# A change to a kernel

A Trainium2 kernel in raw Bass. Each change is traced through the code before it is run; then its result is given, and at the end why.

## The inputs

From the reference program:

~~~python
kernel_name = 'mk_seq_preln_d1_jaxref_r4_5ad24f'
_drawn_inputs = setup_inputs
def setup_inputs(seed: int=0):
    np.random.seed(seed)
    _w = jnp.asarray
    def _L0_attn_setup():
        import jax, jax.numpy as jnp
        import numpy as np
        EMB = 256
        HEADS = 16
        key = jax.random.key(seed)
        ks = jax.random.split(key, 6)
        s = 1.0 / np.sqrt(EMB)
        x = jax.random.normal(ks[0], (2, 512, EMB), dtype=jnp.float32)
        Wk = jax.random.normal(ks[1], (EMB, EMB), dtype=jnp.float32) * s
        Wq = jax.random.normal(ks[2], (EMB, EMB), dtype=jnp.float32) * s
        Wv = jax.random.normal(ks[3], (EMB, EMB), dtype=jnp.float32) * s
        Wo = jax.random.normal(ks[4], (EMB, EMB), dtype=jnp.float32) * s
        bo = jax.random.normal(ks[5], (EMB,), dtype=jnp.float32) * s
        return {'x': x, 'Wk': Wk, 'Wq': Wq, 'Wv': Wv, 'Wo': Wo, 'bo': bo}
    _L0_attn_in = _L0_attn_setup()
    def _L0_ffn_setup():
        import jax, jax.numpy as jnp
        import numpy as np
        B, T, D = (4, 512, 256)
        H, DH, E, SEL = (8, 64, 5, 2)
        def _topk_mask(logits, k):
            _, idx = jax.lax.top_k(logits, k)
            return jnp.sum(jax.nn.one_hot(idx, logits.shape[-1], dtype=logits.dtype), axis=-2)
        key = jax.random.key(seed)
        ks = jax.random.split(key, 7)
        s = 0.02
        x = jax.random.normal(ks[0], (B, T, D), dtype=jnp.float32)
        Wq = jax.random.normal(ks[1], (D, H * DH), dtype=jnp.float32) * s
        Wk = jax.random.normal(ks[2], (D, H * DH), dtype=jnp.float32) * s
        Ws = jax.random.normal(ks[3], (D, H * E), dtype=jnp.float32) * s
        Wd = jax.random.normal(ks[4], (D, H * E), dtype=jnp.float32) * s
        Wv = jax.random.normal(ks[5], (E, D, DH), dtype=jnp.float32) * s
        Wo = jax.random.normal(ks[6], (E, DH, D), dtype=jnp.float32) * s
        return {'x': x, 'Wq': Wq, 'Wk': Wk, 'Ws': Ws, 'Wd': Wd, 'Wv': Wv, 'Wo': Wo}
    _L0_ffn_in = _L0_ffn_setup()
    _d = {'L0_attn_x': _L0_attn_in['x'], 'L0_attn_Wk': _L0_attn_in['Wk'], 'L0_attn_Wq': _L0_attn_in['Wq'], 'L0_attn_Wv': _L0_attn_in['Wv'], 'L0_attn_Wo': _L0_attn_in['Wo'], 'L0_attn_bo': _L0_attn_in['bo'], 'L0_ffn_Wq': _L0_ffn_in['Wq'], 'L0_ffn_Wk': _L0_ffn_in['Wk'], 'L0_ffn_Ws': _L0_ffn_in['Ws'], 'L0_ffn_Wd': _L0_ffn_in['Wd'], 'L0_ffn_Wv': _L0_ffn_in['Wv'], 'L0_ffn_Wo': _L0_ffn_in['Wo']}
    _x0 = _d['L0_attn_x']
    _d['L0_attn_x'] = jax.random.normal(jax.random.fold_in(jax.random.key(seed), 1), (32, 512, 256), dtype=_x0.dtype)
    del _x0
    return _d
def setup_inputs(seed=0):
    import zlib
    import numpy as np
    out = dict(_drawn_inputs(seed))
    spreads = {}
    factors = {'L0_attn_Wk': 2.908,
     'L0_attn_Wq': 2.859,
     'L0_ffn_Wq': 8.0,
     'L0_ffn_Wk': 8.0,
     'L0_ffn_Ws': 6.204,
     'L0_ffn_Wd': 5.668,
     'L0_ffn_Wv': 2.857,
     'L0_ffn_Wo': 2.765}
    for name, (base, spread) in spreads.items():
        noise = np.random.default_rng([zlib.crc32(name.encode()), seed]).standard_normal(out[name].shape)
        drawn = base * np.exp(spread * noise) if base else spread * noise
        out[name] = jnp.asarray(drawn.astype(out[name].dtype))
    for name, factor in factors.items():
        out[name] = (out[name] * factor).astype(out[name].dtype)
    return out
~~~

## The kernel

This version passes the check below. Parts that the changes do not touch are left out, as marked.

~~~python
from contextlib import ExitStack
import numpy as np
import concourse.bass as bass
from concourse import mybir
NB, T, D = 32, 512, 256
F32, BF, F32R = mybir.dt.float32, mybir.dt.bfloat16, mybir.dt.float32r
ALU, ACT, AX = mybir.AluOpType, mybir.ActivationFunctionType, mybir.AxisListType
A_FROM, E_FROM, V_FROM = 0, 6, 7
F_FROM, X_FROM, U_FROM = 30, 35, 36
MIX, MIX_MORE = (33, 37, 40, 43), (34, 38, 42, 43)
PERIOD, FIRST, BEYOND = 16, -20, 64
SPLIT = -4
PLACE = {
    "front": [(28, 1), (29, 1), (32, 1), (33, 1), (34, 2), (37, 1), (40, 1), (40, 2)],
    "tx": [(-16, 2), (-15, 2)],
    "tn": [(26, 2), (26, 2)],
    "pj": [(-14, 1), (-13, 1), (-12, 1), (-11, 2)],
    "v": [(-12, 2), (-7, 2)],
    "wo": [(23, 0), (23, 1)],
    "gates": [(29, 2), (30, 1), (30, 2), (31, 1)],
    "fo": [(57, 1), (58, 1), (59, 1), (60, 2)],
    "tu": [(54, 1), (54, 1), (54, 2)],
# ... lines 23 to 28 left out
HOLD = {"mx": 0.5, "fmx": 0.5}
# ... lines 30 to 41 left out
BANK = banks()
THREE = ((0, 0), (1, 0), (0, 1))
class Waits:
    def __init__(self, e):
        self.e, self.seen = e, {}
    def wait_ge(self, sem, value):
        if value > self.seen.get(sem, 0):
            self.e.wait_ge(sem, value)
            self.seen[sem] = value
class Count(dict):
    def __missing__(self, key):
        return 0
    def up(self, key):
        self[key] += 1
        return self[key]
def program(nc, t):
    nb = t["nb"]
    ctx = ExitStack()
    with ctx:
        def sb(name, shape, dt=F32):
            return ctx.enter_context(nc.sbuf_tensor("s_" + name, shape, dt))
        def sem(name):
            return ctx.enter_context(nc.semaphore("m_" + name))
        def dram(name, shape, dt):
            return nc.dram_tensor("w_" + name, shape, dt, kind="Internal").ap()
# ... lines 67 to 89 left out
        ks = sb("ks", [128, 8, 512], F32R)
        v32 = sb("v32", [128, 2, 4, 16, 17])
        mxa = sb("mxa", [128, 2, 16])
        mrow = sb("mrow", [16, 128], F32R)
        pa = sb("pa", [128, 3, 1024])
        t1 = sb("t1", [128, 512])
        rca = sb("rca", [128, 16])
        comb = sb("comb", [128, 512])
        ont = sb("ont", [128, 2, 512])
        xf = sb("xf", [128, 2, 2, 512], F32R)
        xg = sb("xg", [128, 4, 400])
        base = sb("base", [128, 64, 5])
        cmp = sb("cmp", [128, 4, 64, 4], BF)
        rank = sb("rank", [128, 64, 5])
        mask = sb("mask", [128, 2, 4, 2, 8, 5])
        sg = sb("sg", [128, 4, 8, 5])
        wvx = sb("wvx", [128, 4, 8, 5])
        vh = sb("vh", [128, 4, 4, 64])
        ff = sb("ff", [128, 3, 2, 512])
        fh = sb("fh", [128, 2, 2, 512], F32R)
        mxf = sb("mxf", [128, 2, 8])
# ... lines 111 to 117 left out
        w2 = sb("w2", [128, 4, 2, 5])
        pu = sb("pu", [128, 640])
        uu = sb("uu", [128, 4, 320])
        ut = sb("ut", [128, 3, 512])
        ots = sb("ots", [128, 4, 128])
        pmax = ctx.enter_context(nc.psum_tensor("pmax", [128, 1024], F32))
        pexp = ctx.enter_context(nc.psum_tensor("pexp", [128, 1024], F32))
        oa = ctx.enter_context(nc.psum_tensor("oa", [128, 512], F32))
        of = ctx.enter_context(nc.psum_tensor("of", [128, 512], F32))
        bank = [ctx.enter_context(nc.psum_tensor(f"bank{i}", [128, 512], F32)) for i in range(2)]
        parts = dram("parts", [2, 2, 2, 2, 128, 512], F32)
        rows_a = dram("rows_a", [2, 16, 128], F32)
        rows_f = dram("rows_f", [2, 8, 128], F32)
        m = {n: sem(n) for n in (
            "w_ident w_wq w_wk w_wv w_wo w_bo w_fq w_fk w_fg w_fo x xr0 xr1 xr2 out pw pi0 pi1 mw mr fw fr "
            "tpx tpn pj am mt av ae apv wo fg fj fm ft fe fpv sm tro trs tu fo "
            "whi xt hi ml vev exa na nf xf xg sgx fhi ff mfr exf osb ssb ots ut "
            "wlo xfl v vea nma vef nmf lo mxa ta comb ont resa mask cmp sgr mxf w2 resf init "
            "ginit rsa rsf xb fv sum um ua ranked wvx").split()}
        def at(q, r):
            d = q - r
            return d // PERIOD if d % PERIOD == 0 and 0 <= d < PERIOD * nb else None
        def within(q, first, n):
            for k in range(n):
                if (b := at(q, first + k)) is not None:
                    return b, k
            return None, 0
        def due(q, s, name, i):
            r, slot = PLACE[name][i]
            return at(q, r) if slot == s else None
        def spot(name, i):
            r, slot = PLACE[name][i]
            return r + slot // 2
        def rows(b):
            return xa[:, b % 3, :, :]
        triples = range(FIRST, PERIOD * (nb - 1) + BEYOND)
        def sync_program(e):
            w = Waits(e)
            def load(b):
                if b:
                    w.wait_ge(m["tpx"], 2 * b)
                if b >= 3:
                    w.wait_ge(m["tpn"], 2 * (b - 2))
                e.dma_start(xn[:, :, :], t["x"][b].rearrange("(c p) n -> p c n", p=128)).then_inc(m["x"], 16)
            def load_again(b):
                if b >= 3:
                    w.wait_ge(m["out"], 16 * (b - 2))
                e.dma_start(rows(b), t["x"][b].rearrange("(c p) n -> p c n", p=128)).then_inc(m[f"xr{b % 3}"], 16)
            def store(b):
                w.wait_ge(m["resf"], 4 * (b + 1))
                if b:
                    w.wait_ge(m["out"], 16 * b)
                e.dma_start(t["out"][b].rearrange("(c p) n -> p c n", p=128), rows(b)).then_inc(m["out"], 16)
            def parts_out(b, k4):
                k = 4 * b + k4
                c, z = divmod(k4, 2)
                w.wait_ge(m["lo"], k + 1)
                if k:
                    w.wait_ge(m["pw"], 16 * k)
                if b >= 2:
                    w.wait_ge(m[f"pi{c}"], 128 * (b - 1))
                e.dma_start(parts[b % 2, c, z].rearrange("s p n -> p s n"),
                            pt[:, :, :].bitcast(F32)).then_inc(m["pw"], 16)
            def parts_in(b, c, z):
                w.wait_ge(m["pw"], 16 * (4 * b + 2 * c + z + 1))
                w.wait_ge(m["init"], 1)
                if b:
                    w.wait_ge(m["ae"], 32 * (b - 1) + 16 * c + 16)
                src = parts[b % 2, c, z].rearrange("s (d i g) n -> g (s d) i n", i=4, g=2)
                dst = (qs, ks)[z]
                for g in range(2):
                    both, high = ((0, 32), (16, 0))[z]
                    e.dma_start(dst[64 * g + both:64 * g + both + 32, 4 * c:4 * c + 4, :].bitcast(F32),
                                src[g]).then_inc(m[f"pi{c}"], 16)
                    e.dma_start(dst[64 * g + high:64 * g + high + 16, 4 * c:4 * c + 4, :].bitcast(F32),
                                src[g, 0:16]).then_inc(m[f"pi{c}"], 16)
            def maxima_out(b, j):
                k = 4 * b + j
                w.wait_ge(m["ml"], k + 1)
                if k:
                    w.wait_ge(m["mw"], 16 * k)
                if k >= 2:
                    w.wait_ge(m["mr"], 32 * (k - 1))
                e.dma_start(rows_a[k % 2], mrow[:, :].bitcast(F32)).then_inc(m["mw"], 16)
# ... lines 202 to 212 left out
            def expert_maxima_out(b, p):
                pair = 4 * b + p
                w.wait_ge(m["mfr"], pair + 1)
                if pair:
                    w.wait_ge(m["fw"], 16 * pair)
                if pair >= 2:
                    w.wait_ge(m["fr"], 32 * (pair - 1))
                e.dma_start(rows_f[pair % 2], frow[:, :].bitcast(F32)).then_inc(m["fw"], 16)
# ... lines 221 to 231 left out
            for q in triples:
# ... lines 233 to 248 left out
                for j in range(4):
                    if (b := at(q, spot("mx", j))) is not None:
                        maxima_out(b, j)
                for p in range(4):
                    if (b := at(q, spot("fmx", p))) is not None:
                        expert_maxima_out(b, p)
                if (b := at(q, -2)) is not None:
                    parts_in(b, 0, 0)
                    parts_in(b, 0, 1)
                if (b := at(q, 6)) is not None:
                    parts_in(b, 1, 0)
                    parts_in(b, 1, 1)
                for j in range(4):
                    if (b := at(q, spot("mx", j))) is not None:
                        maxima_in(b, j)
                for p in range(4):
                    if (b := at(q, spot("fmx", p))) is not None:
                        expert_maxima_in(b, p)
                for k4 in range(4):
                    if (b := at(q, spot("pj", k4))) is not None:
                        parts_out(b, k4)
                if (b := at(q, 63)) is not None:
                    store(b)
                if (b := at(q, 16)) is not None:
                    load_again(b)
                if q > FIRST and (b := at(q, -20)) is not None:
                    load(b)
            for name in m:
                if name.startswith("w_"):
                    w.wait_ge(m[name], 32 if name == "w_fo" else 16)
            w.wait_ge(m["x"], 16 * nb)
            for i in range(3):
                if i < nb:
                    w.wait_ge(m[f"xr{i}"], 16 * len(range(i, nb, 3)))
            w.wait_ge(m["pw"], 16 * 4 * nb)
            w.wait_ge(m["pi0"], 128 * nb)
            w.wait_ge(m["pi1"], 128 * nb)
            w.wait_ge(m["mw"], 16 * 4 * nb)
            w.wait_ge(m["mr"], 32 * 4 * nb)
            w.wait_ge(m["fw"], 16 * 4 * nb)
            w.wait_ge(m["fr"], 32 * 4 * nb)
            w.wait_ge(m["out"], 16 * nb)
        def tensor_program(e):
            w = Waits(e)
            free = {}
            def take(place, *gone):
                for name, value in free.get(place, ()):
                    w.wait_ge(m[name], value)
                free[place] = gone
                return bank[place] if place in (0, 1) else (pmax if place == "max" else pexp)
            def transpose_x(b, f):
                w.wait_ge(m["w_ident"], 16)
                w.wait_ge(m["na"], b + 1)
                bk = take(BANK["tx", f], ("xt", 2 * b + f + 1))
                for i in range(4):
                    r = e.transpose(bk[:, 128 * i:128 * i + 128], xn[:, i, 128 * f:128 * f + 128], ident[:, :])
                r.then_inc(m["tpx"], 1)
            def project(b, k4):
                c, z = divmod(k4, 2)
                w.wait_ge(m["w_wk" if z else "w_wq"], 16)
                w.wait_ge(m["xt"], 2 * (b + 1))
                bk = take(BANK["pj", k4], ("lo", 4 * b + k4 + 1))
                for f in range(2):
                    r = e.matmul(bk[:, :], (wq, wk)[z][:, f, 128 * c:128 * c + 128], xt[:, f, :],
                                 start=(f == 0), stop=(f == 1))
                r.then_inc(m["pj"], 1)
            def scores_max(b, i, qc):
                w.wait_ge(m[f"pi{i // 4}"], 128 * (b + 1))
                ps = take("max", ("mxa", 32 * b + 4 * i + qc + 1))
                for g in range(2):
                    r = e.matmul(ps[:, 512 * g:512 * g + 512], qs[64 * g:64 * g + 48, i, 128 * qc:128 * qc + 128],
                                 ks[64 * g:64 * g + 48, i, :], start=True, stop=True)
                r.then_inc(m["am"], 1)
            def transpose_max(b, j):
                w.wait_ge(m["mxa"], 32 * b + 8 * j + 8)
                bk = take(BANK["mx", j], ("ml", 4 * b + j + 1))
                e.transpose(bk[0:16, 0:128], mxa[:, (4 * b + j) % 2, :], ident[:, :]).then_inc(m["mt"], 1)
            def values(b, i2):
                w.wait_ge(m["w_wv"], 16)
                w.wait_ge(m["xt"], 2 * (b + 1))
                bk = take(BANK["v", i2], ("vev", 2 * b + i2 + 1))
                for i in range(2):
                    for f in range(2):
                        tc = 2 * i2 + i
                        r = e.matmul(bk[:, 256 * i:256 * i + 256], xt[:, f, 128 * tc:128 * tc + 128], wv[:, f, :],
                                     start=(f == 0), stop=(f == 1))
                r.then_inc(m["av"], 1)
            def scores_exp(b, j, kc, y):
                i = 2 * j + y
                w.wait_ge(m["init"], 1)
                w.wait_ge(m["mr"], 32 * (4 * b + j + 1))
                ps = take("exp", ("exa", 32 * b + 8 * j + 2 * kc + y + 1))
                for g in range(2):
                    r = e.matmul(ps[:, 512 * g:512 * g + 512], ks[64 * g:64 * g + 49, i, 128 * kc:128 * kc + 128],
                                 qs[64 * g:64 * g + 49, i, :], start=True, stop=True)
                r.then_inc(m["ae"], 1)
            def attend(b, j, kc):
                step = 32 * b + 8 * j + 2 * kc
                w.wait_ge(m["exa"], step + 2)
                w.wait_ge(m["vev"], 2 * b + kc // 2 + 1)
                w.wait_ge(m["ginit"], 1)
                w.wait_ge(m["init"], 1)
                if kc == 0 and 4 * b + j:
                    w.wait_ge(m["ta"], 4 * b + j)
                for h in range(4):
                    r = e.matmul(oa[32 * h:32 * h + 17, :], v32[:, b % 2, kc, 4 * j + h, :],
                                 pa[:, (step + h // 2) % 3, 512 * (h % 2):512 * (h % 2) + 512],
                                 start=(kc == 0), stop=(kc == 3))
                r.then_inc(m["apv"], 1)
            def out_project(b, i2):
                w.wait_ge(m["w_wo"], 16)
                w.wait_ge(m["ont"], 2 * (b + 1))
                bk = take(BANK["wo", i2], ("resa", 2 * b + i2 + 1))
                for i in range(2):
                    for f in range(2):
                        tc = 2 * i2 + i
                        r = e.matmul(bk[:, 256 * i:256 * i + 256], ont[:, f, 128 * tc:128 * tc + 128], wo[:, f, :],
                                     start=(f == 0), stop=(f == 1))
                r.then_inc(m["wo"], 1)
            def transpose_n(b, f):
                w.wait_ge(m["nf"], b + 1)
                bk = take(BANK["tn", f], ("xfl", 2 * b + f + 1))
                for i in range(4):
                    r = e.transpose(bk[:, 128 * i:128 * i + 128], xn[:, i, 128 * f:128 * f + 128], ident[:, :])
                r.then_inc(m["tpn"], 1)
            def gates(b, i):
                w.wait_ge(m["wlo"], 3)
                w.wait_ge(m["xfl"], 2 * (b + 1))
                bk = take(BANK["gates", i], ("cmp", 4 * b + i + 1))
                for n, (x, y) in enumerate(THREE):
                    for f in range(2):
                        r = e.matmul(bk[:, 0:400], xf[:, x, f, 128 * i:128 * i + 128], fg[:, y, f, :],
                                     start=(n + f == 0), stop=(n + f == 3))
                r.then_inc(m["fg"], 1)
            def front(b, k8):
                p, z = divmod(k8, 2)
                w.wait_ge(m["wlo"], 3)
                w.wait_ge(m["xfl"], 2 * (b + 1))
                bk = take(BANK["front", k8], ("ff", 8 * b + k8 + 1))
                for n, (x, y) in enumerate(THREE):
                    for f in range(2):
                        r = e.matmul(bk[:, :], (fq, fk)[z][:, y, f, 128 * p:128 * p + 128], xf[:, x, f, :],
                                     start=(n + f == 0), stop=(n + f == 3))
                r.then_inc(m["fj"], 1)
            def expert_max(b, p, qc):
                pair, B = 4 * b + p, p % 2
                w.wait_ge(m["fhi"], 2 * pair + 2)
                ps = take("max", ("mxf", 4 * pair + qc + 1))
                for u in range(2):
                    r = e.matmul(ps[:, 512 * u:512 * u + 512], fh[64 * u:64 * u + 64, B, 0, 128 * qc:128 * qc + 128],
                                 fh[64 * u:64 * u + 64, B, 1, :], start=True, stop=True)
                r.then_inc(m["fm"], 1)
            def transpose_expert_max(b, p):
                pair = 4 * b + p
                w.wait_ge(m["mxf"], 4 * pair + 4)
                bk = take(BANK["fmx", p], ("mfr", pair + 1))
                e.transpose(bk[0:8, 0:128], mxf[:, pair % 2, :], ident[:, :]).then_inc(m["ft"], 1)
            def expert_exp(b, p, kc):
                pair = 4 * b + p
                w.wait_ge(m["ff"], 2 * pair + 2)
                w.wait_ge(m["init"], 1)
                w.wait_ge(m["fr"], 32 * (pair + 1))
                ps = take("exp", ("exf", 4 * pair + kc + 1))
# ... lines 412 to 416 left out
                                 shift[64 * u:64 * u + 64, pair % 2, :], start=False, stop=True)
                r.then_inc(m["fe"], 1)
            def expert_attend(b, p, kc):
                pair = 4 * b + p
                step = 4 * pair + kc
                w.wait_ge(m["exf"], step + 1)
                w.wait_ge(m["fv"], 9 * (pair + 1))
                if kc == 0 and pair:
                    w.wait_ge(m["osb"], pair)
                for u in range(2):
                    for c in range(2):
                        r = e.matmul(of[64 * u + 32 * c:64 * u + 32 * c + 32, :],
                                     vh[:, kc, 2 * (p % 2) + u, 32 * c:32 * c + 32],
                                     pf[:, step % 3, 512 * u:512 * u + 512], start=(kc == 0), stop=(kc == 3))
                r.then_inc(m["fpv"], 1)
            def expert_sums(b, p):
                pair = 4 * b + p
                w.wait_ge(m["sum"], 4 * (pair + 1))
                w.wait_ge(m["exf"], 4 * pair + 4)
                w.wait_ge(m["init"], 1)
                bk = take(BANK["sums", p], ("ssb", pair + 1))
                for a in range(2):
# ... lines 439 to 444 left out
            def transpose_outputs(b, p):
                pair = 4 * b + p
                w.wait_ge(m["osb"], pair + 1)
                bk = take(BANK["tro", p], ("ots", pair + 1))
                for i in range(4):
                    r = e.transpose(bk[:, 128 * i:128 * i + 128], osb[:, 128 * i:128 * i + 128], ident[:, :])
                r.then_inc(m["tro"], 1)
            def transpose_sums(b, p):
                pair = 4 * b + p
                w.wait_ge(m["ssb"], pair + 1)
                bk = take(BANK["trs", p], ("w2", pair + 1))
                for i in range(4):
                    r = e.transpose(bk[:, 128 * i:128 * i + 128], ssb[:, 128 * i:128 * i + 128], ident[:, :])
                r.then_inc(m["trs"], 1)
            def transpose_u(b, k3):
                mm = (128, 128, 64)[k3]
                w.wait_ge(m["ua"], 14 * (b + 1))
                w.wait_ge(m["um"], 16 * (b + 1))
                bk = take(BANK["tu", k3], ("ut", 3 * b + k3 + 1))
                for i in range(4):
                    r = e.transpose(bk[0:mm, 128 * i:128 * i + 128], uu[:, i, 128 * k3:128 * k3 + mm], ident[:, :])
                r.then_inc(m["tu"], 1)
            def expert_out(b, tc):
                w.wait_ge(m["w_fo"], 32)
                w.wait_ge(m["ut"], 3 * (b + 1))
                bk = take(BANK["fo", tc], ("resf", 4 * b + tc + 1))
                for k3, mm in enumerate((128, 128, 64)):
                    r = e.matmul(bk[:, 0:256], ut[0:mm, k3, 128 * tc:128 * tc + 128],
                                 fo[0:mm, k3, :], start=(k3 == 0), stop=(k3 == 2))
                r.then_inc(m["fo"], 1)
# ... lines 475 to 545 left out
        def scalar_program(e):
            w = Waits(e)
            def copy_xt(b, f):
                w.wait_ge(m["tpx"], 2 * b + f + 1)
                if b:
                    w.wait_ge(m["av"], 2 * b)
                    w.wait_ge(m["pj"], 4 * b)
                e.copy(xt[:, f, :], bank[BANK["tx", f]][:, :]).then_inc(m["xt"], 1)
            def high_part(b, k4):
                k = 4 * b + k4
                w.wait_ge(m["pj"], k + 1)
                if k:
                    w.wait_ge(m["pw"], 16 * k)
                e.copy(pt[:, 0, :], bank[BANK["pj", k4]][:, :]).then_inc(m["hi"], 1)
            def copy_max(b, j):
                k = 4 * b + j
                w.wait_ge(m["mt"], k + 1)
                if k:
                    w.wait_ge(m["mw"], 16 * k)
                e.copy(mrow[:, :], bank[BANK["mx", j]][0:16, 0:128]).then_inc(m["ml"], 1)
            def copy_v(b, i2):
                w.wait_ge(m["av"], 2 * b + i2 + 1)
                w.wait_ge(m["ginit"], 1)
                if b >= 2:
                    w.wait_ge(m["apv"], 16 * (b - 2) + 14 + 2 * i2)
                e.copy(v32[:, b % 2, 2 * i2:2 * i2 + 2, :, 0:16],
                       bank[BANK["v", i2]][:, :].rearrange("p (i h d) -> p i h d", i=2, h=16)
                       ).then_inc(m["vev"], 1)
            def exponential(b, j, kc, y):
                step = 32 * b + 8 * j + 2 * kc + y
                w.wait_ge(m["ae"], step + 1)
                if step >= 3:
                    w.wait_ge(m["apv"], (step - 3) // 2 + 1)
                e.activation(pa[:, step % 3, :], pexp[:, :], ACT.Exp, scale=0.0625).then_inc(m["exa"], 1)
            def normal(x, out, k):
                for i in range(4):
                    r = e.activation(out[:, i, :], x[:, i, :], ACT.Identity, bias=nm[:, k, i:i + 1],
                                     scale=rs[:, k, i:i + 1])
                return r
            def copy_xf(b, f):
                w.wait_ge(m["tpn"], 2 * b + f + 1)
                if b:
                    w.wait_ge(m["fj"], 8 * b)
                    w.wait_ge(m["fg"], 4 * b)
                e.copy(xf[:, 0, f, :], bank[BANK["tn", f]][:, :]).then_inc(m["xf"], 1)
            def copy_gates(b, i):
                w.wait_ge(m["fg"], 4 * b + i + 1)
                if b:
                    w.wait_ge(m["fv"], 36 * b)
                    w.wait_ge(m["mask"], b)
                e.copy(xg[:, i, :], bank[BANK["gates", i]][:, 0:400]).then_inc(m["xg"], 1)
            def sigmoid_exp(b):
                w.wait_ge(m["xg"], 4 * b + 4)
                if b:
                    w.wait_ge(m["wvx"], b)
                e.activation(sg[:, :, :, :].rearrange("p i h e -> p i (h e)"), xg[:, :, 320:360], ACT.Exp,
                             scale=-1.0).then_inc(m["sgx"], 1)
# ... lines 603 to 612 left out
            def copy_expert_max(b, p):
                pair = 4 * b + p
                w.wait_ge(m["ft"], pair + 1)
                if pair:
                    w.wait_ge(m["fw"], 16 * pair)
                e.copy(frow[:, :], bank[BANK["fmx", p]][0:8, 0:128]).then_inc(m["mfr"], 1)
            def expert_exponential(b, p, kc):
                step = 4 * (4 * b + p) + kc
                w.wait_ge(m["fe"], step + 1)
                if step >= 3:
                    old = step - 3
                    w.wait_ge(m["fpv"], old + 1)
                    if old % 4 == 3:
                        w.wait_ge(m["sm"], old // 4 + 1)
                    else:
                        w.wait_ge(m["sum"], 4 * (old // 4) + (4 if old % 4 == 2 else 2))
                e.activation(pf[:, step % 3, :], pexp[:, :], ACT.Exp, scale=0.125).then_inc(m["exf"], 1)
            def copy_out(b, p):
                pair = 4 * b + p
                w.wait_ge(m["fpv"], 4 * pair + 4)
                if pair:
                    w.wait_ge(m["tro"], pair)
                e.copy(osb[:, :], of[:, :]).then_inc(m["osb"], 1)
            def copy_sums(b, p):
                pair = 4 * b + p
                w.wait_ge(m["sm"], pair + 1)
                if pair:
                    w.wait_ge(m["trs"], pair)
                e.copy(ssb[:, :], bank[BANK["sums", p]][:, :]).then_inc(m["ssb"], 1)
            def copy_tokens(b, p):
                pair = 4 * b + p
                w.wait_ge(m["tro"], pair + 1)
                if pair:
                    w.wait_ge(m["um"], 4 * pair)
                e.copy(ots[:, :, :], bank[BANK["tro", p]][:, :].rearrange("p (i d) -> p i d", d=128)
                       ).then_inc(m["ots"], 1)
            def copy_u(b, k3):
                mm = (128, 128, 64)[k3]
                w.wait_ge(m["tu"], 3 * b + k3 + 1)
                if b:
                    w.wait_ge(m["fo"], 4 * b)
                e.copy(ut[0:mm, k3, :], bank[BANK["tu", k3]][0:mm, :]).then_inc(m["ut"], 1)
            def other(q, s):
                for j in range(4):
# ... lines 657 to 690 left out
            def weights():
                for i, (name, to, n) in enumerate((("w_fq", fq, 512), ("w_fk", fk, 512), ("w_fg", fg, 400))):
                    w.wait_ge(m[name], 16)
                    e.copy(to[:, 0, :, :], ff[:, i, :, 0:n]).then_inc(m["whi"], 1)
# ... lines 695 to 719 left out
        def vector_program(e):
            w, n = Waits(e), Count()
            def step(instruction):
                instruction.then_inc(m["v"], 1)
                return n.up("v")
            def initial():
                e.memset(oa[:, :], 0.0)
                e.memset(ones[:, :], 1.0)
                e.memset(shift[:, :, :].bitcast(F32), 0.0)
                for i in range(5):
                    e.memset(base[:, :, i:i + 1], float(i))
                for g in range(2):
                    e.memset(ks[64 * g + 32:64 * g + 64, :, :].bitcast(F32), 1.0)
                k = step(e.memset(sel[:, :].bitcast(F32), 0.0))
                w.wait_ge(m["v"], k)
                e.memset(sel[0:1, :].bitcast(F32), 1.0)
                e.memset(sel[64:65, :].bitcast(F32), 1.0).then_inc(m["init"], 1)
            def statistics(x, k, some):
                made = [step(e.bn_stats(st[:, k, i, :], x[:, i, :])) for i in some]
                for i, value in zip(some, made):
                    w.wait_ge(m["v"], value)
                    n["mv", k] = step(e.bn_aggr(mv[:, k, i, :], st[:, k, i, :]))
            def variance(k):
                w.wait_ge(m["v"], n["mv", k])
                return e.tensor_scalar_add(ve[:, k, :], mv[:, k, :, 1], 1e-5)
            def shift_rows(k):
                return e.scalar_tensor_tensor(nm[:, k, :], mv[:, k, :, 0], -1.0, rs[:, k, :], ALU.mult, ALU.mult)
            def low_part(b, k4):
                k = 4 * b + k4
                w.wait_ge(m["hi"], k + 1)
                e.tensor_tensor(pt[:, 1, :], bank[BANK["pj", k4]][:, :], pt[:, 0, :].bitcast(F32),
                                ALU.subtract).then_inc(m["lo"], 1)
            def row_max(b, i, qc):
                k = 4 * b + i // 2
                w.wait_ge(m["am"], 32 * b + 4 * i + qc + 1)
                if k >= 2:
                    w.wait_ge(m["mt"], k - 1)
                to = mxa[:, k % 2, :].rearrange("p (g n) -> p g n", g=2)
                place = 4 * (i % 2) + qc
                e.tensor_reduce(to[:, :, place:place + 1], pmax[:, :].rearrange("p (g n) -> p g n", g=2), AX.X, ALU.max,
                                negate=True).then_inc(m["mxa"], 1)
# ... lines 761 to 774 left out
            def turn(b, j):
                w.wait_ge(m["comb"], 4 * b + j + 1)
                if b:
                    w.wait_ge(m["wo"], 2 * b)
                e.transpose(ont[:, j // 2, :], comb[:, :]).then_inc(m["ont"], 1)
            def residual_first(b, i2):
                x = rows(b)
                w.wait_ge(m["wo"], 2 * b + i2 + 1)
                w.wait_ge(m["xb"], 4 * (b + 1))
                e.tensor_tensor(x[:, 2 * i2:2 * i2 + 2, :],
                                bank[BANK["wo", i2]][:, :].rearrange("p (i n) -> p i n", i=2),
                                x[:, 2 * i2:2 * i2 + 2, :], ALU.add).then_inc(m["resa"], 1)
# ... lines 787 to 796 left out
            def masks(b):
                w.wait_ge(m["ranked"], 9 * b + 9)
                if b >= 2:
                    w.wait_ge(m["w2"], 4 * (b - 1))
                e.tensor_scalar(mask[:, b % 2, :, :, :, :].rearrange("p i z h e -> p (i z h e)"),
                                rank[:, :, :].rearrange("p g e -> p (g e)"), 1.5, None,
                                ALU.is_lt).then_inc(m["mask"], 1)
            def sigmoid(b):
                w.wait_ge(m["sgx"], b + 1)
                k = step(e.tensor_scalar_add(sg[:, :, :, :], sg[:, :, :, :], 1.0))
                w.wait_ge(m["v"], k)
                e.reciprocal(sg[:, :, :, :], sg[:, :, :, :]).then_inc(m["sgr"], 1)
            def weights():
                for i, (to, n) in enumerate(((fq, 512), (fk, 512), (fg, 400))):
                    w.wait_ge(m["whi"], i + 1)
                    e.tensor_tensor(to[:, 1, :, :], ff[:, i, :, 0:n], to[:, 0, :, :].bitcast(F32),
                                    ALU.subtract).then_inc(m["wlo"], 1)
            def low_xf(b, f):
                w.wait_ge(m["xf"], 2 * b + f + 1)
                e.tensor_tensor(xf[:, 1, f, :], bank[BANK["tn", f]][:, :], xf[:, 0, f, :].bitcast(F32),
                                ALU.subtract).then_inc(m["xfl"], 1)
            def expert_row_max(b, p, qc):
                pair = 4 * b + p
                w.wait_ge(m["fm"], 4 * pair + qc + 1)
                if pair >= 2:
                    w.wait_ge(m["ft"], pair - 1)
                to = mxf[:, pair % 2, :].rearrange("p (u n) -> p u n", u=2)
                e.tensor_reduce(to[:, :, qc:qc + 1], pmax[:, :].rearrange("p (u n) -> p u n", u=2), AX.X, ALU.max,
                                negate=True).then_inc(m["mxf"], 1)
            def expert_weights(b, p):
                pair = 4 * b + p
                bk = bank[BANK["trs", p]][:, :].rearrange("p (i a u z) -> p i u a z", i=4, a=2, u=2)
                w.wait_ge(m["trs"], pair + 1)
                k = step(e.tensor_reduce(rcf[:, :, :], bk[:, :, :, :, 0], AX.X, ALU.add))
                w.wait_ge(m["v"], k)
                k = step(e.reciprocal(rcf[:, :, :], rcf[:, :, :]))
                w.wait_ge(m["v"], k)
                w.wait_ge(m["mask"], b + 1)
                if pair:
                    w.wait_ge(m["um"], 4 * pair)
                e.tensor_tensor(w2[:, :, :, :], mask[:, b % 2, :, 1, 2 * p:2 * p + 2, :],
                                rcf[:, :, :].unsqueeze(3).to_broadcast([128, 4, 2, 5]), ALU.mult).then_inc(m["w2"], 1)
            def residual_second(b, tc):
                x = rows(b)
                w.wait_ge(m["fo"], 4 * b + tc + 1)
                e.tensor_tensor(x[:, tc, :], bank[BANK["fo", tc]][:, 0:256], x[:, tc, :], ALU.add).then_inc(m["resf"], 1)
            def other(q, s):
                for f in range(2):
                    if (b := due(q, s, "tn", f)) is not None:
# ... lines 846 to 862 left out
            for q in triples:
# ... lines 864 to 888 left out
                if (b := at(q, 24)) is not None:
                    statistics(rows(b), 1, (2, 3))
                    if b:
                        w.wait_ge(m["rsf"], b)
                    variance(1).then_inc(m["vef"], 1)
                if (b := at(q, 25)) is not None:
                    w.wait_ge(m["rsf"], b + 1)
                    if b:
                        w.wait_ge(m["nf"], b)
                    shift_rows(1).then_inc(m["nmf"], 1)
                if (b := at(q, 32)) is not None:
                    sigmoid(b)
                if (b := at(q, 33)) is not None:
                    masks(b)
                if (b := at(q, -18)) is not None:
                    w.wait_ge(m["x"], 16 * (b + 1))
                    if b:
                        w.wait_ge(m["nma"], b)
                    statistics(xn, 0, (0, 1, 2, 3))
                    if b:
                        w.wait_ge(m["rsa"], b)
                    variance(0).then_inc(m["vea"], 1)
                if (b := at(q, -17)) is not None:
                    w.wait_ge(m["rsa"], b + 1)
                    if b:
                        w.wait_ge(m["na"], b)
                    shift_rows(0).then_inc(m["nma"], 1)
        def gpsimd_program(e):
            w, n = Waits(e), Count()
            def add_bias(b):
                x = rows(b)
                w.wait_ge(m["w_bo"], 16)
                w.wait_ge(m[f"xr{b % 3}"], 16 * (b // 3 + 1))
                for i in range(4):
                    e.tensor_tensor(x[:, i, :], x[:, i, :], bo[:, :], ALU.add).then_inc(m["xb"], 1)
            def ranks(b):
                w.wait_ge(m["init"], 1)
                if b:
                    w.wait_ge(m["mask"], b)
                e.tensor_copy(rank[:, :, :], base[:, :, :]).then_inc(m["ranked"], 1)
                w.wait_ge(m["cmp"], 4 * b + 4)
# ... lines 930 to 936 left out
            def weights_in(b):
                w.wait_ge(m["mask"], b + 1)
                w.wait_ge(m["sgr"], b + 1)
                if b:
                    w.wait_ge(m["fv"], 36 * b)
                e.tensor_tensor(wvx[:, :, :, :], sg[:, :, :, :], mask[:, b % 2, :, 0, :, :],
                                ALU.mult).then_inc(m["wvx"], 1)
            def mix_values(b, p, some):
                pair = 4 * b + p
                to = vh[:, :, 2 * (p % 2):2 * (p % 2) + 2, :]
                prod = pu[:, 0:512].rearrange("p (i u k) -> p i u k", i=4, u=2)
                w.wait_ge(m["wvx"], b + 1)
                w.wait_ge(m["xg"], 4 * b + 4)
                if pair >= 2:
                    w.wait_ge(m["fpv"], 4 * (pair - 1))
                for x in some:
                    if n["ua"]:
                        w.wait_ge(m["ua"], n["ua"])
                    if x == 1 and pair:
                        w.wait_ge(m["fv"], 9 * pair)
                    if x > 1:
                        w.wait_ge(m["fv"], 9 * pair + 2 * x - 1)
                    e.tensor_tensor(
                        prod if x else to,
                        xg[:, :, 64 * x:64 * x + 64].unsqueeze(2).to_broadcast([128, 4, 2, 64]),
                        wvx[:, :, 2 * p:2 * p + 2, x:x + 1].to_broadcast([128, 4, 2, 64]),
                        ALU.mult).then_inc(m["fv"], 1)
                    if x:
                        w.wait_ge(m["fv"], 9 * pair + 2 * x)
                        e.tensor_tensor(to, to, prod, ALU.add).then_inc(m["fv"], 1)
                        n["fv"] = 9 * pair + 2 * x + 1
            def add_sums(b, p, kc):
                pair = 4 * b + p
                first = 4 * pair
                w.wait_ge(m["exf"], first + kc + 1)
                for u in range(2):
                    cut = slice(512 * u, 512 * u + 512)
                    if kc == 1:
                        was = pf[:, first % 3, cut]
                        if pair:
                            w.wait_ge(m["sm"], pair)
                    else:
                        was = acc[:, u, :]
                        w.wait_ge(m["sum"], 4 * pair + u + 1)
                    e.tensor_tensor(acc[:, u, :], was, pf[:, (first + kc) % 3, cut], ALU.add).then_inc(m["sum"], 1)
            def mix_outputs(b, p, u):
                pair = 4 * b + p
                h = 2 * p + u
                w.wait_ge(m["ots"], pair + 1)
                w.wait_ge(m["w2"], pair + 1)
                if h == 0 and b:
                    w.wait_ge(m["tu"], 3 * b)
                if n["fv"]:
                    w.wait_ge(m["fv"], n["fv"])
                for i2 in range(2):
                    cut = slice(2 * i2, 2 * i2 + 2)
                    if n["ua"]:
                        w.wait_ge(m["ua"], n["ua"])
                    to = pu[:, :].rearrange("p (i n) -> p i n", i=2) if h else uu[:, cut, :]
                    e.tensor_tensor(
                        to.rearrange("p i (e k) -> p i e k", k=64),
                        ots[:, cut, 64 * u:64 * u + 64].unsqueeze(2).to_broadcast([128, 2, 5, 64]),
                        w2[:, cut, u, :].unsqueeze(3).to_broadcast([128, 2, 5, 64]), ALU.mult).then_inc(m["um"], 1)
                    if h:
                        w.wait_ge(m["um"], 4 * pair + 2 * u + i2 + 1)
                        e.tensor_tensor(uu[:, cut, :], uu[:, cut, :], to, ALU.add).then_inc(m["ua"], 1)
                        n.up("ua")
            e.memset(nhalf[:, :], -0.5)
            e.memset(v32[:, :, :, :, 16:17], 1.0).then_inc(m["ginit"], 1)
            w.wait_ge(m["ginit"], 1)
            for q in triples:
                if (b := at(q, 25)) is not None:
                    w.wait_ge(m["vef"], b + 1)
                    if b:
                        w.wait_ge(m["nf"], b)
                    e.tensor_tensor(rs[:, 1, :], ve[:, 1, :], nhalf[:, :], ALU.pow).then_inc(m["rsf"], 1)
                if (b := at(q, -17)) is not None:
                    w.wait_ge(m["vea"], b + 1)
                    if b:
                        w.wait_ge(m["na"], b)
# ... lines 1017 to 1019 left out
                for p in range(4):
                    if (b := at(q, 37 + 4 * p)) is not None:
                        add_sums(b, p, 1)
                    if (b := at(q, 38 + 4 * p)) is not None:
                        add_sums(b, p, 2)
                for p in range(4):
                    if (b := at(q, 40 + 4 * p)) is not None:
                        mix_outputs(b, p, 0)
                    if (b := at(q, 41 + 4 * p)) is not None:
                        mix_outputs(b, p, 1)
                if (b := at(q, 33)) is not None:
                    weights_in(b)
                for p in range(4):
                    if (b := at(q, MIX[p])) is not None:
                        mix_values(b, p, (0, 1))
                    if (b := at(q, MIX_MORE[p])) is not None:
                        mix_values(b, p, (2, 3, 4))
                if (b := at(q, 18)) is not None:
                    add_bias(b)
        block = ctx.enter_context(nc.Block())
        block.sync(sync_program)
        block.tensor(tensor_program)
# ... lines 1042 to 1044 left out
def kernel(L0_attn_x, L0_attn_Wk, L0_attn_Wq, L0_attn_Wv, L0_attn_Wo, L0_attn_bo, L0_ffn_Wq, L0_ffn_Wk, L0_ffn_Ws,
# ... lines 1046 to 1048 left out
    def qk(w):
        return np.asarray(w).T.reshape(256, 2, 8, 16).transpose(0, 1, 3, 2).reshape(256, 256)
# ... lines 1051 to 1065 left out
    nb = arrays["x"].shape[0]
    nc = bacc.Bacc("TRN2", target_bir_lowering=False, num_devices=1)
    t = {k: nc.dram_tensor("in_" + k, v.shape, mybir.dt.from_np(v.dtype), kind="ExternalInput").ap()
         for k, v in arrays.items()}
    t["out"] = nc.dram_tensor("out_y", (nb, T, D), mybir.dt.float32, kind="ExternalOutput").ap()
# ... lines 1071 to 1075 left out
~~~

## The check

Each version is built for the chip and then run in the instruction-level simulator with its race detector on. The run must end, and the outputs must be finite and agree with the reference within bounds. A version can fail by a data race, a semaphore race, a deadlock, NaN or inf, wrong values, a read of memory that it has not written, or a refusal by the build. The simulator fills memory that was never written with NaN and refuses most reads of bytes that still belong to an earlier tile. The race detector takes semaphore waits and drains, with what follows from them, as order. Queue order serves between TensorE's matmuls and transposes, except in the row-tile case below; on another engine it does not order a compute instruction's write after an earlier compute instruction's read, whatever the distance. It also counts as data races, when nothing orders them, two engines on one PSUM bank and 32-partition quadrant, reads included; two matmuls from different row tiles of one tiling mode into one bank and quadrant; and two Pool instructions in which different Q7 cores both read or both write the same 16 partitions, the cores being counted from each operand's start partition. A wait on an engine's compute instruction covers its earlier compute instructions. Most reads of SBUF or PSUM bytes last written under another tensor's name are refused, padding included.

## Change 1, to the kernel above

~~~diff
--- before.py
+++ after.py
@@ -132,7 +132,7 @@
             "w_ident w_wq w_wk w_wv w_wo w_bo w_fq w_fk w_fg w_fo x xr0 xr1 xr2 out pw pi0 pi1 mw mr fw fr "
             "tpx tpn pj am mt av ae apv wo fg fj fm ft fe fpv sm tro trs tu fo "
             "whi xt hi ml vev exa na nf xf xg sgx fhi ff mfr exf osb ssb ots ut "
-            "wlo xfl v vea nma vef nmf lo mxa ta comb ont resa mask cmp sgr mxf w2 resf init "
+            "wlo xfl v vea nma vef nmf lo mxa ta comb ont resa mask cmp sgr lv lu mxf w2 resf init "
             "ginit rsa rsf xb fv sum um ua ranked wvx").split()}
         def at(q, r):
             d = q - r
@@ -180,7 +180,7 @@
                             pt[:, :, :].bitcast(F32)).then_inc(m["pw"], 16)
             def parts_in(b, c, z):
                 w.wait_ge(m["pw"], 16 * (4 * b + 2 * c + z + 1))
-                w.wait_ge(m["init"], 1)
+                w.wait_ge(m["ginit"], 1)
                 if b:
                     w.wait_ge(m["ae"], 32 * (b - 1) + 16 * c + 16)
                 src = parts[b % 2, c, z].rearrange("s (d i g) n -> g (s d) i n", i=4, g=2)
@@ -252,7 +252,7 @@
                 for p in range(4):
                     if (b := at(q, spot("fmx", p))) is not None:
                         expert_maxima_out(b, p)
-                if (b := at(q, -2)) is not None:
+                if (b := at(q, -2)) is not None and b:
                     parts_in(b, 0, 0)
                     parts_in(b, 0, 1)
                 if (b := at(q, 6)) is not None:
@@ -267,6 +267,8 @@
                 for k4 in range(4):
                     if (b := at(q, spot("pj", k4))) is not None:
                         parts_out(b, k4)
+                        if b == 0 and k4 < 2:
+                            parts_in(0, 0, k4)
                 if (b := at(q, 63)) is not None:
                     store(b)
                 if (b := at(q, 16)) is not None:
@@ -335,7 +337,7 @@
                 r.then_inc(m["av"], 1)
             def scores_exp(b, j, kc, y):
                 i = 2 * j + y
-                w.wait_ge(m["init"], 1)
+                w.wait_ge(m["ginit"], 1)
                 w.wait_ge(m["mr"], 32 * (4 * b + j + 1))
                 ps = take("exp", ("exa", 32 * b + 8 * j + 2 * kc + y + 1))
                 for g in range(2):
@@ -420,7 +422,10 @@
                 pair = 4 * b + p
                 step = 4 * pair + kc
                 w.wait_ge(m["exf"], step + 1)
-                w.wait_ge(m["fv"], 9 * (pair + 1))
+                if b == nb - 1:
+                    w.wait_ge(m["lv"], 9 * (p + 1))
+                else:
+                    w.wait_ge(m["fv"], 9 * (pair + 1))
                 if kc == 0 and pair:
                     w.wait_ge(m["osb"], pair)
                 for u in range(2):
@@ -458,8 +463,11 @@
                 r.then_inc(m["trs"], 1)
             def transpose_u(b, k3):
                 mm = (128, 128, 64)[k3]
-                w.wait_ge(m["ua"], 14 * (b + 1))
-                w.wait_ge(m["um"], 16 * (b + 1))
+                if b == nb - 1:
+                    w.wait_ge(m["lu"], 15)
+                else:
+                    w.wait_ge(m["ua"], 14 * (b + 1))
+                    w.wait_ge(m["um"], 16 * (b + 1))
                 bk = take(BANK["tu", k3], ("ut", 3 * b + k3 + 1))
                 for i in range(4):
                     r = e.transpose(bk[0:mm, 128 * i:128 * i + 128], uu[:, i, 128 * k3:128 * k3 + mm], ident[:, :])
@@ -642,7 +650,9 @@
             def copy_tokens(b, p):
                 pair = 4 * b + p
                 w.wait_ge(m["tro"], pair + 1)
-                if pair:
+                if b == nb - 1 and p:
+                    w.wait_ge(m["lu"], 4 * p - 1)
+                elif pair:
                     w.wait_ge(m["um"], 4 * pair)
                 e.copy(ots[:, :, :], bank[BANK["tro", p]][:, :].rearrange("p (i d) -> p i d", d=128)
                        ).then_inc(m["ots"], 1)
@@ -728,8 +738,6 @@
                 e.memset(shift[:, :, :].bitcast(F32), 0.0)
                 for i in range(5):
                     e.memset(base[:, :, i:i + 1], float(i))
-                for g in range(2):
-                    e.memset(ks[64 * g + 32:64 * g + 64, :, :].bitcast(F32), 1.0)
                 k = step(e.memset(sel[:, :].bitcast(F32), 0.0))
                 w.wait_ge(m["v"], k)
                 e.memset(sel[0:1, :].bitcast(F32), 1.0)
@@ -832,10 +840,63 @@
                 k = step(e.reciprocal(rcf[:, :, :], rcf[:, :, :]))
                 w.wait_ge(m["v"], k)
                 w.wait_ge(m["mask"], b + 1)
-                if pair:
+                if b == nb - 1 and p:
+                    w.wait_ge(m["lu"], 4 * p - 1)
+                elif pair:
                     w.wait_ge(m["um"], 4 * pair)
                 e.tensor_tensor(w2[:, :, :, :], mask[:, b % 2, :, 1, 2 * p:2 * p + 2, :],
                                 rcf[:, :, :].unsqueeze(3).to_broadcast([128, 4, 2, 5]), ALU.mult).then_inc(m["w2"], 1)
+            def last_values(p, some):
+                b = nb - 1
+                pair = 4 * b + p
+                to = vh[:, :, 2 * (p % 2):2 * (p % 2) + 2, :]
+                prod = pa[:, 0, 0:512].rearrange("p (i u k) -> p i u k", i=4, u=2)
+                w.wait_ge(m["wvx"], b + 1)
+                w.wait_ge(m["xg"], 4 * b + 4)
+                w.wait_ge(m["apv"], 16 * nb)
+                if pair >= 2:
+                    w.wait_ge(m["fpv"], 4 * (pair - 1))
+                if b:
+                    w.wait_ge(m["fv"], 36 * b)
+                for x in some:
+                    if x == 1 and p:
+                        w.wait_ge(m["lv"], 9 * p)
+                    if x > 1:
+                        w.wait_ge(m["lv"], 9 * p + 2 * x - 1)
+                    if x and n["lu"]:
+                        w.wait_ge(m["lu"], n["lu"])
+                    e.tensor_tensor(
+                        prod if x else to,
+                        xg[:, :, 64 * x:64 * x + 64].unsqueeze(2).to_broadcast([128, 4, 2, 64]),
+                        wvx[:, :, 2 * p:2 * p + 2, x:x + 1].to_broadcast([128, 4, 2, 64]),
+                        ALU.mult).then_inc(m["lv"], 1)
+                    n.up("lv")
+                    if x:
+                        w.wait_ge(m["lv"], 9 * p + 2 * x)
+                        e.tensor_tensor(to, to, prod, ALU.add).then_inc(m["lv"], 1)
+                        n.up("lv")
+            def last_outputs(p, u):
+                b = nb - 1
+                h = 2 * p + u
+                w.wait_ge(m["ots"], 4 * b + p + 1)
+                w.wait_ge(m["w2"], 4 * b + p + 1)
+                w.wait_ge(m["lv"], n["lv"])
+                if h == 0 and b:
+                    w.wait_ge(m["tu"], 3 * b)
+                    w.wait_ge(m["ua"], 14 * b)
+                    w.wait_ge(m["um"], 16 * b)
+                to = pa[:, 1:3, :].rearrange("p x n -> p (x n)")[:, 0:1280].rearrange("p (i n) -> p i n", i=4)
+                to = to if h else uu[:, :, :]
+                if h:
+                    w.wait_ge(m["lu"], 2 * h - 1)
+                e.tensor_tensor(
+                    to.rearrange("p i (e k) -> p i e k", k=64),
+                    ots[:, :, 64 * u:64 * u + 64].unsqueeze(2).to_broadcast([128, 4, 5, 64]),
+                    w2[:, :, u, :].unsqueeze(3).to_broadcast([128, 4, 5, 64]), ALU.mult).then_inc(m["lu"], 1)
+                if h:
+                    w.wait_ge(m["lu"], 2 * h)
+                    e.tensor_tensor(uu[:, :, :], uu[:, :, :], to, ALU.add).then_inc(m["lu"], 1)
+                n["lu"] = 2 * h + 1
             def residual_second(b, tc):
                 x = rows(b)
                 w.wait_ge(m["fo"], 4 * b + tc + 1)
@@ -900,6 +961,15 @@
                     sigmoid(b)
                 if (b := at(q, 33)) is not None:
                     masks(b)
+                for p in range(4):
+                    if at(q, MIX[p]) == nb - 1:
+                        last_values(p, (0, 1))
+                    if at(q, MIX_MORE[p]) == nb - 1:
+                        last_values(p, (2, 3, 4))
+                    if at(q, 40 + 4 * p) == nb - 1:
+                        last_outputs(p, 0)
+                    if at(q, 41 + 4 * p) == nb - 1:
+                        last_outputs(p, 1)
                 if (b := at(q, -18)) is not None:
                     w.wait_ge(m["x"], 16 * (b + 1))
                     if b:
@@ -1002,7 +1072,10 @@
                         e.tensor_tensor(uu[:, cut, :], uu[:, cut, :], to, ALU.add).then_inc(m["ua"], 1)
                         n.up("ua")
             e.memset(nhalf[:, :], -0.5)
-            e.memset(v32[:, :, :, :, 16:17], 1.0).then_inc(m["ginit"], 1)
+            e.memset(v32[:, :, :, :, 16:17], 1.0)
+            for g in range(2):
+                r = e.memset(ks[64 * g + 32:64 * g + 64, :, :].bitcast(F32), 1.0)
+            r.then_inc(m["ginit"], 1)
             w.wait_ge(m["ginit"], 1)
             for q in triples:
                 if (b := at(q, 25)) is not None:
@@ -1023,16 +1096,16 @@
                     if (b := at(q, 38 + 4 * p)) is not None:
                         add_sums(b, p, 2)
                 for p in range(4):
-                    if (b := at(q, 40 + 4 * p)) is not None:
+                    if (b := at(q, 40 + 4 * p)) is not None and b < nb - 1:
                         mix_outputs(b, p, 0)
-                    if (b := at(q, 41 + 4 * p)) is not None:
+                    if (b := at(q, 41 + 4 * p)) is not None and b < nb - 1:
                         mix_outputs(b, p, 1)
                 if (b := at(q, 33)) is not None:
                     weights_in(b)
                 for p in range(4):
-                    if (b := at(q, MIX[p])) is not None:
+                    if (b := at(q, MIX[p])) is not None and b < nb - 1:
                         mix_values(b, p, (0, 1))
-                    if (b := at(q, MIX_MORE[p])) is not None:
+                    if (b := at(q, MIX_MORE[p])) is not None and b < nb - 1:
                         mix_values(b, p, (2, 3, 4))
                 if (b := at(q, 18)) is not None:
                     add_bias(b)
~~~

### Trace

1. Hunks in order.
- Semaphores `lv`, `lu` added.
- `parts_in`: `init` wait becomes `ginit` (DMA into `qs`, `ks`).
- Sync: `parts_in(b,0,*)` at -2 skipped for b=0; `parts_in(0,0,k4)` issued right after `parts_out(0,k4)`, k4<2.
- `scores_exp`: `init` becomes `ginit`.
- `expert_attend`, `transpose_u`, `copy_tokens`, `expert_weights`: for b=31 the waits move from `fv`/`ua`/`um` to `lv`/`lu`.
- Vector `initial`: `ks` memsets removed.
- New Vector functions `last_values`, `last_outputs`: touch `vh`, `pa`, `xg`, `wvx`, `ots`, `w2`, `uu`; called at `MIX`, `MIX_MORE`, 40+4p, 41+4p for b=31.
- Pool prologue: `ks` memsets added, `ginit` on the last one.
- Pool `mix_outputs`, `mix_values` skipped for b=31.

2. Pool prologue. Three writes follow `nhalf`: `v32[..., 16:17]` on 128 partitions, then `ks[32:64]`, then `ks[96:128]`; only the last increments `ginit`. Does `ginit` cover the `v32` write? A wait on an engine's compute instruction covers its earlier compute instructions, so `attend`, `copy_v` and `parts_in` stay ordered.

3. Do different Q7 cores write the same 16 partitions in these unordered Pool instructions? The check counts cores from each operand's start partition. The `v32` memset starts at 0: core k writes partitions 16k..16k+15, so cores 2 and 3 write 32..63, cores 6 and 7 write 96..127. The memset of `ks[32:64]` starts at 32: core 0 writes 32..47, core 1 writes 48..63. Partitions 32..47 are thus written by core 2 in one instruction and core 0 in the next; 96..111 by core 6 and then core 0. No wait or drain stands between `e.memset(v32...)` and the loop `for g in range(2)`; `w.wait_ge(m["ginit"], 1)` comes only afterwards. The Trainium skill, GPSIMD Engine Reference, warns that consecutive Pool instructions are no barrier between Q7 cores. The rule as stated names partitions, not bytes, so `v32` and `ks` being different tensors does not excuse the pair. `nhalf` and `v32` both start at partition 0 (shape of `nhalf` left out), same cores, which is why the earlier prologue was clean. The two `ks` memsets between themselves cover disjoint partitions. This pair matches the detector's rule on every schedule, among Pool's first four instructions.

4. `parts_in` against the memsets. For z=1, `both, high = (16, 0)`: the DMA writes `ks[16:48]` and `ks[80:112]`, overlapping the memset rows 32..47 and 96..111. `w.wait_ge(m["ginit"], 1)` orders it after both. Row 48 (and 112) stays 1.0 for the 49-row matmul, which waits on `ginit` too. `scores_exp` also reads `qs` row 48; its writer `maxima_in` is left out, and `mr` is still waited on.

5. Moved `parts_in(0,0,k4)`. `spot("pj")` gives -14, -13, -12, -10. After `parts_out(0,0)`: wait `pw >= 16*(0+0+0+1) = 16`, met by that DMA alone. After `parts_out(0,1)`: `pw >= 32`. `parts_out(0,1)` itself waits `pw >= 16` first, so `pw` counts stay exact. `pi0`: 4 DMAs × 16 per call, 128 after both, and `scores_max` waits 128. The next `pi0` increments at b=1 wait `ae >= 16`, which follows that wait on TensorE. Totals `128 * nb` are unchanged. No cycle: the only prerequisites are `pw` and `ginit`.

6. `lv` counts. Per p: x=0 gives 1, x=1..4 give 2 each, 9 in all. p=0: x=1 multiply makes 2, wait `9p+2x = 2`, add makes 3; x=2 waits `9p+2x-1 = 3`; x=4 waits 7, 8, ends at 9. p=1: x=1 waits 9 before rewriting `prod`. `expert_attend` waits 9, 18, 27, 36. Consistent.

7. `last_values` buffers. `prod` is `pa[:, 0, 0:512]`, last read by `attend`; `apv >= 16*nb = 512` is the final count (16 per batch), and that wait also covers the `exa` writes. `vh` half reuse: p=0, pair 124 waits `fpv >= 492`, all of pair 122; p=2 waits 500, pair 124 done. Pool's last `vh` writes: `fv >= 36*31 = 1116`, which is Pool's new total. All operands are SBUF starting at partition 0. Attention for b=31 lies far before period 33 (`wo` at 23), so the wait cannot block.

8. Among the remaining `fv`/`um`/`ua` waits at b=31: `copy_gates` and `weights_in` wait `36*b = 1116`; `copy_tokens` and `expert_weights` at p=0 wait `um >= 496 = 16*31`; `last_outputs` waits `ua >= 434 = 14*31`. All are reachable totals. `expert_sums`, `other` and the final waits of the Pool program are left out.

9. `lu` counts. h=0: one increment, 1. h≥1: wait `2h-1`, multiply to 2h, wait 2h, add to 2h+1. h=7 ends at 15, as `transpose_u` waits. `copy_tokens(p)` and `expert_weights(p)` wait `4p-1`: p=1 gives 3, after h=1; p=3 gives 11, after h=5. These cover the reads of `ots` and `w2`. Scratch `pa[:, 1:3]` is 2048 contiguous floats, 1280 used as 4×320, disjoint from `pa[:, 0]`; its `apv` wait was taken earlier on the same engine. `uu` overwrite at h=0 waits `tu >= 93`.

10. Could Vector's queue deadlock? Vector order for b=31: q33 values p0, q34, q37 p1, q38, q40 p2(0,1) then outputs(0,0), q41 outputs(0,1), q42 p2 rest, q43 p3 both, q44 outputs(1,0). `masks` precedes `last_values(0)`, and Pool's `weights_in` at 33 needs only `mask`, `sgr`, `fv`. `last_outputs(0,0)` at q40 needs `w2 >= 125` from `expert_weights(31,0)` on Vector itself, and `last_values(3)` at q43 needs `fpv >= 504`, which depends on `expert_row_max` on Vector. Their placement sits in `other` and lines left out; this cannot be settled from the printed lines, and it would occur only in the last batch.

11. Weighing. Steps 4 to 9 close on explicit waits. Step 10 is a possible late deadlock, unproven. Step 3 is certain on every schedule if the rule applies by partition as worded, and it is met at the very start of the run. The residual doubt is whether the detector requires the same bytes. The forecast is a data race between the `v32` and `ks` memsets on Pool.

Verdict before the run: it fails with a data race (chance of passing: 30 in 100).

### Result

The version failed with a data race.

~~~text
RaceCondition: Serialization hazard (Pool instruction with Q7 core 2 writing SBUF partitions 32-47 then Pool instruction with Q7 core 0 writing SBUF partitions 32-47): the earlier instruction is Pool instruction #6 and engine Pool is only synchronized with Pool instructions through #4 when the current instruction issues; two Q7 cores both reading, or both writing, the same 16 SBUF partitions at the same time can corrupt data and hang the Pool engine (seen on trn2 hardware). Make the Pool engine wait for the earlier instruction's completion before it issues the current one.
Earlier instruction:
I-42846 :  PL Memset out=[dt.float32@s_v32_set+16:[[2176, 128], [17, 128]]] mode=Const constant=1065353216 
Current instruction:
I-42847 :  PL Memset out=[dt.float32@s_ks_set+131072:[[4096, 32], [1, 4096]]] mode=Const constant=1065353216 
~~~

## Trying a fix

Step 3 found it: #6 is the `v32` memset (core 2 on partitions 32-47), and the current `s_ks` memset starts at partition 32, so core 0 writes them. The repair must align cores; one `ks` memset from partition 0 does so and leaves `ginit` at 1.

~~~diff
--- before.py
+++ after.py
@@ -1074,7 +1074,5 @@
             e.memset(nhalf[:, :], -0.5)
             e.memset(v32[:, :, :, :, 16:17], 1.0)
-            for g in range(2):
-                r = e.memset(ks[64 * g + 32:64 * g + 64, :, :].bitcast(F32), 1.0)
-            r.then_inc(m["ginit"], 1)
+            e.memset(ks[:, :, :].bitcast(F32), 1.0).then_inc(m["ginit"], 1)
             w.wait_ge(m["ginit"], 1)
             for q in triples:
~~~

Both memsets start at partition 0 and span 128 partitions, so each core stays on its own 16. The extra rows of `ks` are overwritten by `parts_in`, which waits for `ginit`; rows 48 and 112 stay 1.0. The count stays 1, and no allocation changes. The main risk is a fault hidden until now: Vector's placement of `last_outputs` and `last_values` in the last batch, resting partly on left-out lines. A pass is more likely. Chance of passing: 78 in 100.

The patched version passed the check.

The run confirms that one `ks` memset from partition 0 removes the race, and that the changed kernel runs to its end with correct values; it was not run on a chip. The patch cures the fault: each core now keeps to its own 16 partitions, with no order added and `ginit` still at 1. It gives up only the two-part fill. "The repair must align cores" is too strong: a completion wait between the memsets would also do.

## Why change 1 failed

The rule comes from the check and the message: where different Q7 cores both write, or both read, the same 16 partitions, the two instructions need a completion wait or an explicit drain between them, whatever the tensors. Before the change the `ks` memsets ran on VectorE, where the rule does not apply. The Pool prologue then held only the `nhalf` and `v32` memsets.

The message says that this can corrupt data and hang the Pool engine, as seen on trn2 hardware. The Trainium skill, GPSIMD Engine Reference, confirms that consecutive Pool instructions are no barrier.

The trace in hindsight. Step 3 decided it, by the check's start-partition counting. Some statements are false or too wide, though none decided the verdict. Step 1 says that for b=31 the waits move to `lv`/`lu`; at p=0 `copy_tokens` and `expert_weights` keep their `um` wait, as step 8 says. Step 10 puts p2(0,1) before outputs(0,0) at q40; the one loop `for p in range(4)` reaches `last_outputs(0, 0)` at p=0, before `last_values(2, (0, 1))` at p=2. Step 8 says that the final waits of the Pool program are left out; the end of that program is printed, its loop closes with `add_bias(b)`, and no waits follow. The same sentence calls `expert_sums` and `other` left out, though parts of both are printed. Step 3's "first four instructions" fits only a count from the start of `gpsimd_program`; the message numbers the `v32` memset #6. The counts hold on recount: `lv` 9 per p, `lu` 15, `fv` 1116, `um` 496, `ua` 434, `apv` 512. The message settles step 11's doubt: `s_v32` and `s_ks` are different tensors, and shared partitions suffice. Step 10's possible deadlock rested on left-out lines; the patched version leaves `last_values` and `last_outputs` unchanged and the simulator run ended, so no such deadlock arose there. Step 3's remark on `nhalf`, step 4's on `maxima_in` and step 7's placement of attention also rested on left-out lines.

To carry over. When a memset or other compute instruction moves to Pool, compare the start partition and partition range of each operand with those of the Pool instructions near it: outputs with outputs, and inputs with inputs. Where the ranges overlap but different cores serve the same 16 partitions, counted from each operand's start, look for a completion wait or an explicit drain between the instructions, even if the tensors differ.
